# A change to a kernel

A Trainium2 kernel in raw Bass for eight cores. Each change is traced through the code before it is run; then its result is given, and at the end why.

## The inputs

From the reference program:

~~~python
kernel_name = 'mk_seq_postln_d1_jaxref_1024_1dc81e'
def setup_inputs(seed: int = 0):
    np.random.seed(seed)
    _w = jnp.asarray
    def _L0_attn_setup():
        import jax, jax.numpy as jnp
        import numpy as np
        N_HEADS = 16
        CHUNK = 128
        def _phi(x):
            return jax.nn.elu(x) + 1.0
        key = jax.random.key(seed)
        ks = jax.random.split(key, 5)
        d = 1024
        scale = (2.0 / (d + d)) ** 0.5
        W = lambda k: jax.random.normal(k, (d, d), jnp.float32) * scale
        return {'x': jax.random.normal(ks[0], (4, 4096, d), jnp.float32), 'Wq': W(ks[1]), 'bq': jnp.zeros((d,), jnp.float32), 'Wk': W(ks[2]), 'bk': jnp.zeros((d,), jnp.float32), 'Wv': W(ks[3]), 'bv': jnp.zeros((d,), jnp.float32), 'Wo': W(ks[4]), 'bo': jnp.zeros((d,), jnp.float32)}
    _L0_attn_in = _L0_attn_setup()
    def _L0_ffn_setup():
        import jax, jax.numpy as jnp
        import numpy as np
        TOP_K = 2
        key = jax.random.key(seed)
        k1, k2, k3 = jax.random.split(key, 3)
        B, S, H, E = (4, 2048, 1024, 8)
        x = jax.random.normal(k1, (B, S, H), dtype=jnp.float32)
        gate_w = jax.random.normal(k2, (E, H), dtype=jnp.float32) / np.sqrt(H)
        gate_b = jnp.zeros((E,), dtype=jnp.float32)
        expert_w = jax.random.normal(k3, (E, H, H), dtype=jnp.float32) / np.sqrt(H)
        expert_b = jnp.zeros((E, H), dtype=jnp.float32)
        return {'x': x, 'gate_w': gate_w, 'gate_b': gate_b, 'expert_w': expert_w, 'expert_b': expert_b}
    _L0_ffn_in = _L0_ffn_setup()
    _d = {
        "L0_attn_x": _L0_attn_in["x"],
        "L0_attn_Wq": _L0_attn_in["Wq"],
        "L0_attn_bq": _L0_attn_in["bq"],
        "L0_attn_Wk": _L0_attn_in["Wk"],
        "L0_attn_bk": _L0_attn_in["bk"],
        "L0_attn_Wv": _L0_attn_in["Wv"],
        "L0_attn_bv": _L0_attn_in["bv"],
        "L0_attn_Wo": _L0_attn_in["Wo"],
        "L0_attn_bo": _L0_attn_in["bo"],
        "L0_ffn_gate_w": _L0_ffn_in["gate_w"],
        "L0_ffn_gate_b": _L0_ffn_in["gate_b"],
        "L0_ffn_expert_w": _L0_ffn_in["expert_w"],
        "L0_ffn_expert_b": _L0_ffn_in["expert_b"],
    }
    _x0 = _d["L0_attn_x"]
    _d["L0_attn_x"] = jax.random.normal(jax.random.fold_in(jax.random.key(seed), 1), (8, 4096, 1024), dtype=_x0.dtype)
    del _x0
    return _d
~~~

## The kernel

This version passes the check below.

~~~python
import numpy as np
from contextlib import ExitStack
import concourse.bass as bass
import concourse.mybir as mybir
from concourse.bass_utils import run_bass_kernel_spmd
F32 = mybir.dt.float32
BF16 = mybir.dt.bfloat16
I32 = mybir.dt.int32
U32 = mybir.dt.uint32
AF = mybir.ActivationFunctionType
ALU = mybir.AluOpType
AX = mybir.AxisListType
S = 4096
DM = 1024
NE = 8
KB = 8
NCH = 32
NSC = 8
CAP = 4096
NROW = NE * CAP + 128
NT = 39
NDYN = 31
FW = 1048
F_TOK, F_POS, F_GATE = 1040, 1041, 1043
BW = 1056
OOB = 1 << 20
EPS = 1e-5
W_AT = 16512
ORDER = [0, 1, 2, 4, 5, 6, 3, 7]
C_TRI, C_IOTA, C_B16, C_B32, C_P, C_T1 = 0, 128, 144, 160, 176, 177
C_BQ, C_BK, C_BV, C_GB, C_GW, C_TOK = 178, 186, 194, 202, 210, 274
C_N = 306
class Streams:
    def __init__(self, nc, es):
        self.nc = nc
        self.es = es
        self.q = {k: [] for k in ("PE", "DVE", "ACT", "POOL", "SP")}
        self.sem = {}
        self.seen = {k: {} for k in self.q}
    def _sem(self, name):
        if name not in self.sem:
            self.sem[name] = [self.es.enter_context(self.nc.semaphore(name)), 0]
        return self.sem[name]
    def wait(self, eng, *toks):
        for tok in toks:
            if tok is None or tok[1] <= 0:
                continue
            name, val = tok
            if self.seen[eng].get(name, 0) >= val:
                continue
            self.seen[eng][name] = val
            h = self._sem(name)[0]
            self.q[eng].append(lambda e, h=h, v=val: e.wait_ge(h, v))
    def op(self, eng, fn, inc=None, k=1):
        if inc is None:
            self.q[eng].append(fn)
            return None
        s = self._sem(inc)
        s[1] += k
        h = s[0]
        self.q[eng].append(lambda e, fn=fn, h=h, k=k: fn(e).then_inc(h, k))
        return (inc, s[1])
    def last(self, name):
        return (name, self._sem(name)[1])
def build():
    nc = bass.Bass("TRN2", target_bir_lowering=False)
    ext = lambda n, sh, d=F32: nc.dram_tensor(n, sh, d, kind="ExternalInput").ap()
    dx = ext("x", [S, DM])
    dxt = ext("xt", [NSC, 128, KB, 512])
    dw = [ext(n, [128, KB, DM]) for n in ("wq", "wk", "wv", "wo")]
    dew = ext("ew", [NE, 128, KB, DM])
    deb = ext("eb", [NE, DM])
    dbo = ext("bo", [128, DM])
    dcb = ext("cb", [128, C_N])
    dcc = ext("cc", [128, 256])
    dout = nc.dram_tensor("out", [S, DM], F32, kind="ExternalOutput").ap()
    drm = lambda n, sh, d: nc.dram_tensor(n, sh, d, kind="Internal").ap()
    escr = drm("escr", [NE, 128, KB * DM], BF16)
    xs = drm("xs", [NROW, BW], BF16)
    xfd = drm("xfd", [NROW, FW], F32)
    y2d = drm("y2d", [S, DM], F32)
    es = ExitStack()
    sb = lambda n, sh, d: es.enter_context(nc.sbuf_tensor(n, sh, d))
    W = [sb(f"W{k}", [128, 8 * DM], BF16) for k in range(KB)]
    wcol = lambda m, k, c0, n: W[k][:, m * DM + c0: m * DM + c0 + n]
    xt = [[wcol(4, k, j * 512, 512) for k in range(KB)] for j in range(2)]
    qt = [[wcol(5, f, j * 512, 512) for f in range(KB)] for j in range(2)]
    kt = [[wcol(6, f, j * 512, 512) for f in range(KB)] for j in range(2)]
    msc = [[wcol(7, 2 * j + hf, 0, 1024) for hf in range(2)] for j in range(2)]
    attn = [wcol(7, 4 + j, 0, 1024) for j in range(2)]
    attnT = [wcol(7, 6 + j, 0, 1024) for j in range(2)]
    AR = sb("AR", [128, 18144], F32)
    ar_at = [0]
    def area(n, d=F32):
        per = 1 if d == F32 else 2
        lo = ar_at[0] * per
        ar_at[0] += n // per
        return (AR[:] if d == F32 else AR[:].bitcast(d))[:, lo:lo + n]
    vext_t = area(8320, BF16)
    vext = lambda j, c: vext_t[:, j * 4160 + c * 1040: j * 4160 + (c + 1) * 1040]
    tmp = area(2048)
    x0c = [area(1024) for j in range(2)]
    ktm = [area(1024, BF16) for j in range(2)]
    x1b = [area(BW, BF16) for j in range(3)]
    x1T = [area(1024, BF16) for j in range(2)]
    cbc = area(1024)
    S_b = [area(1040, BF16) for j in range(2)]
    xf = [area(FW) for j in range(4)][::-1]
    padt = xf[3]
    ar_end = ar_at[0]
    ar_at[0] = 0
    NXT, NXF, NY = 6, 8, 4
    xTb = [area(1024, BF16) for j in range(NXT)]
    XF = [area(FW) for j in range(NXF)]
    Y = [area(1024) for j in range(NY)]
    xb = [area(1040, BF16) for j in range(2)]
    assert ar_end == 18144 and ar_at[0] <= ar_end - FW
    S_f = sb("S_f", [128, 520], F32)
    cb = sb("cbs", [128, C_N], F32)
    id_b = sb("id_b", [128, 128], BF16)
    stri_b = sb("stri_b", [128, 128], BF16)
    ones_b = sb("ones_b", [128, 128], BF16)
    gw_b = sb("gw_b", [128, 64], BF16)
    eb16 = sb("eb16", [16, 1024], BF16)
    tok_i = sb("tok_i", [128, 32], I32)
    acc16 = [sb(f"acc16{j}", [128, 16], BF16) for j in range(2)]
    lnst = [sb(f"lnst{j}", [128, 12], F32) for j in range(3)]
    mnv = [sb(f"mnv{j}", [128, 2], F32) for j in range(3)]
    rstd = [sb(f"rstd{j}", [128, 1], F32) for j in range(3)]
    nmr = [sb(f"nmr{j}", [128, 1], F32) for j in range(3)]
    epst = sb("epst", [128, 1], F32)
    nht = sb("nht", [128, 1], F32)
    rden = [sb(f"rden{j}", [128, 16], F32) for j in range(2)]
    lg = [sb(f"lg{j}", [128, 8], F32) for j in range(2)]
    ngm = [sb(f"ngm{j}", [128, 1], F32) for j in range(2)]
    eg = [sb(f"eg{j}", [128, 8], F32) for j in range(2)]
    sg = [sb(f"sg{j}", [128, 1], F32) for j in range(2)]
    rg = [sb(f"rg{j}", [128, 1], F32) for j in range(2)]
    t8 = [sb(f"t8{j}", [128, 8], F32) for j in range(2)]
    ix8 = [sb(f"ix8{j}", [128, 8], U32) for j in range(2)]
    ixf = [sb(f"ixf{j}", [128, 2], F32) for j in range(2)]
    oh = [sb(f"oh{j}", [128, 16], BF16) for j in range(2)]
    pr = [sb(f"pr{j}", [128, 16], F32) for j in range(2)]
    wT = [sb(f"wT{j}", [16, 128], BF16) for j in range(2)]
    st16 = lambda i: S_f[:, i * 16:(i + 1) * 16]
    st16i = lambda i: S_f[:].bitcast(I32)[:, i * 16:(i + 1) * 16]
    nf, cum, le, len_, pp, pidx = [st16(i) for i in range(6)]
    ni, nx, up, pad_i = [st16i(i) for i in range(6, 10)]
    ecol, scol = S_f[:, 160:162], S_f[:, 162:164]
    tab = S_f[:].bitcast(I32)[:, 164:168]
    PS = es.enter_context(nc.psum_tensor("PS", [128, 4096], F32))
    PSB = PS[:].bitcast(BF16)
    bank = lambda b, n=512: PS[:, b * 512: b * 512 + n]
    bankb = lambda b: PSB[:, b * 1024:(b + 1) * 1024]
    Q = Streams(nc, es)
    bfree = {b: [] for b in range(8)}
    ring = [0]
    def take():
        b = 4 + ring[0] % 4
        ring[0] += 1
        Q.wait("PE", *bfree[b])
        return b
    def dma(eng, sem, out, in_):
        return Q.op(eng, lambda e: e.dma_start(out, in_), inc=sem, k=16)
    limits = {}
    def limit(e, n):
        if n not in limits:
            r = e.alloc_register(f"limit{n}")
            e.reg_mov(r, n)
            limits[n] = r
        return limits[n]
    def scatter(sem, out, idx, in_, last):
        return Q.op("POOL", lambda e: e.indirect_dma_start(
            out=out, out_offset=bass.IndirectOffsetOnAxis(ap=idx, axis=0),
            in_=in_, in_offset=None, bounds_check=limit(e, last), oob_is_err=False),
            inc=sem, k=16)
    def gather(sem, out, in_, idx, last):
        return Q.op("POOL", lambda e: e.indirect_dma_start(
            out=out, out_offset=None, in_=in_,
            in_offset=bass.IndirectOffsetOnAxis(ap=idx, axis=0),
            bounds_check=limit(e, last), oob_is_err=False), inc=sem, k=16)
    v_cb = dma("SP", "dcb", cb[:], dcb)
    v_bo = dma("SP", "dbo", cbc, dbo)
    dma("POOL", "dcc", id_b[:], dcc[:, 0:128])
    v_cc = dma("POOL", "dcc", stri_b[:], dcc[:, 128:256])
    first = [None] * KB
    for k in range(KB):
        dma("POOL", f"dq{k}", xt[0][k], dxt[0, :, k, :])
        first[k] = dma("POOL", f"dq{k}", wcol(0, k, 0, DM), dw[0][:, k, :])
    xt_tok = {0: None}
    def load_xt(s, free):
        Q.wait("POOL", *free)
        j = s % 2
        for k in range(KB):
            xt_tok[s] = dma("POOL", f"dxt{j}", xt[j][k], dxt[s, :, k, :])
    load_xt(1, [])
    for k in range(KB):
        wk_tok = dma("POOL", "dk", wcol(1, k, 0, DM), dw[1][:, k, :])
    for k in range(KB):
        wv_tok = dma("POOL", "dv", wcol(2, k, 0, DM), dw[2][:, k, :])
    for k in range(KB):
        wo_tok = dma("POOL", "dwo", wcol(3, k, 0, DM), dw[3][:, k, :])
    dma("POOL", "deb", eb16[0:8, :], deb)
    v_eb = dma("POOL", "deb", eb16[8:16, :], deb)
    Q.op("DVE", lambda e: e.memset(vext_t, 1.0), inc="cdv")
    Q.op("DVE", lambda e: e.memset(S_f[:], 0.0), inc="cdv")
    Q.op("DVE", lambda e: e.memset(S_b[0], 0.0), inc="cdv")
    Q.op("DVE", lambda e: e.memset(S_b[1], 0.0), inc="cdv")
    Q.op("DVE", lambda e: e.memset(ones_b[:], 1.0), inc="cdv")
    Q.op("DVE", lambda e: e.memset(epst[:], EPS), inc="cdv")
    Q.op("DVE", lambda e: e.memset(nht[:], -0.5), inc="cdv")
    def make_pad(tile):
        v0 = Q.op("DVE", lambda e: e.memset(tile, 0.0), inc="cdv")
        Q.wait("DVE", v0)
        Q.op("DVE", lambda e: e.memset(tile.bitcast(I32)[:, 512:513], OOB), inc="cdv")
        return Q.op("DVE", lambda e: e.memset(
            tile.bitcast(I32)[:, F_TOK:F_TOK + 1], OOB), inc="cdv")
    v_pad = make_pad(padt)
    for j in range(3):
        v_pad = Q.op("DVE", lambda e, j=j: e.memset(x1b[j][:, 1024:BW], 0.0), inc="cdv")
        v_pad = Q.op("DVE", lambda e, j=j: e.memset(xf[j][:, 1024:FW], 0.0), inc="cdv")
    Q.wait("DVE", v_cb)
    Q.op("DVE", lambda e: e.tensor_copy(gw_b[:], cb[:, C_GW:C_GW + 64]), inc="cdv")
    Q.op("DVE", lambda e: e.tensor_copy(tok_i[:], cb[:, C_TOK:C_TOK + 32]), inc="cdv")
    v_const = Q.op("DVE", lambda e: e.tensor_copy(
        acc16[0][:], cb[:, C_B32:C_B32 + 16]), inc="cdv")
    v_bvb = Q.op("DVE", lambda e: e.tensor_copy(
        x1b[0][:, 0:1024].rearrange("p (k m) -> p k m", m=128),
        cb[:, C_BV:C_BV + 8].unsqueeze(2).broadcast_to([128, 8, 128])), inc="cdv")
    acc_tok = [v_const, None]
    Q.wait("ACT", v_cb)
    Q.wait("PE", v_const, v_cc)
    Q.wait("ACT", v_const)
    Q.wait("POOL", v_const)
    zb0 = padt.bitcast(BF16)[:, 0:BW]
    ini_tok = [None]
    def init_rows(e_i, after):
        r = slice(e_i * CAP, e_i * CAP + 128)
        Q.wait("SP", v_pad, after)
        dma("SP", "dini", xs[r, :], zb0)
        ini_tok[0] = dma("SP", "dini", xfd[r, :], padt)
        xf_free[3] = [ini_tok[0]]
    qt_tok = [[None] * KB, [None] * KB]
    kt_tok = [[None] * KB, [None] * KB]
    qt_free = [[], []]
    kt_free = [[], []]
    v_tok = [[[None, None] for _ in range(4)] for _ in range(2)]
    v_free = [[[] for _ in range(4)] for _ in range(2)]
    et_free = [None, None]
    et_n = [0]
    unit_done = {}
    def unit_mm(s, u, b, k):
        j = s % 2
        if u < 16:
            m, f = u // 8, u % 8
            lt = wcol(m, k, f * 128, 128)
            rh = xt[j][k]
        else:
            c, hh = (u - 16) // 2, u % 2
            lt = xt[j][k][:, c * 128:(c + 1) * 128]
            rh = wcol(2, k, hh * 512, 512)
        return Q.op("PE", lambda e: e.matmul(bank(b), lt, rh, start=(k == 0),
                                             stop=(k == KB - 1)),
                    inc="cpe" if k == KB - 1 else None)
    def unit_out(s, u, b, vpe):
        j = s % 2
        unit_done[(s, u)] = vpe
        if u < 16:
            m, f = u // 8, u % 8
            dst = (qt, kt)[m][j][f]
            bc = cb[:, (C_BQ, C_BK)[m] + f:(C_BQ, C_BK)[m] + f + 1]
            i = et_n[0] % 2
            et_n[0] += 1
            e1 = tmp[:, i * 1024:i * 1024 + 512]
            e2 = tmp[:, i * 1024 + 512:(i + 1) * 1024]
            Q.wait("ACT", vpe, et_free[i])
            Q.op("ACT", lambda e: e.activation(e1, bank(b), AF.Exp, bias=bc), inc="cac")
            va = Q.op("ACT", lambda e: e.activation(e2, bank(b), AF.Relu, bias=bc),
                      inc="cac")
            bfree[b] = [va]
            Q.wait("DVE", va, *(qt_free, kt_free)[m][j])
            vd = Q.op("DVE", lambda e: e.scalar_tensor_tensor(
                dst, e1, 1.0, e2, ALU.min, ALU.add), inc="cdv")
            et_free[i] = vd
            (qt_tok, kt_tok)[m][j][f] = vd
        else:
            c, hh = (u - 16) // 2, u % 2
            dst = vext(j, c)[:, hh * 520:(hh + 1) * 520].rearrange(
                "p (h w) -> p h w", w=65)[:, :, 0:64]
            Q.wait("ACT", vpe, *v_free[j][c])
            va = Q.op("ACT", lambda e: e.activation(
                dst, bank(b).rearrange("p (h w) -> p h w", w=64), AF.Copy), inc="cac")
            bfree[b] = [va]
            v_tok[j][c][hh] = va
    def unit(s, u):
        b = take()
        Q.wait("PE", xt_tok[s])
        vpe = None
        for k in range(KB):
            vpe = unit_mm(s, u, b, k)
        unit_out(s, u, b, vpe)
    done = [None] * 8
    for k in range(KB):
        Q.wait("PE", first[k])
        for i in range(8):
            done[i] = unit_mm(0, i, i, k)
    for i in range(8):
        unit_out(0, i, i, done[i])
    for s, us, tok in ((1, range(0, 8), xt_tok[1]), (0, range(8, 16), wk_tok),
                       (0, range(16, 18), wv_tok)):
        Q.wait("PE", tok)
        for u in us:
            i = u % 8
            Q.wait("PE", *bfree[i])
            for k in range(KB):
                vpe = unit_mm(s, u, i, k)
            unit_out(s, u, i, vpe)
    Id = id_b[:]
    ktm_tok, ktm_free = [None, None], [None, None]
    msc_tok, msc_free = [[None, None], [None, None]], [None, None]
    attn_tok, attn_free = [None, None], [None, None]
    attnT_tok, attnT_free = [None, None], [None, None]
    sb_tok = {}
    sf_tok = [None, None]
    sb_free = [None, None]
    rden_tok = [None, None]
    x0_set, x0_free = {}, [None, None]
    x0_add = {}
    res_tok, bn_tok, ln_tok, x1b_tok = {}, {}, {}, {}
    xf_free = [[], [], [], []]
    x1b_free = [[], [], []]
    x1T_tok, x1T_free = {}, [None, None]
    gate_tok, oh_tok, fac_tok = {}, {}, {}
    small_free = [[], []]
    pos_tok, meta_tok = {}, {}
    oh_free = [[], []]
    def preset_x0(g):
        Q.wait("SP", x0_free[g % 2], c_tok[0])
        x0_set[g] = dma("SP", f"dc{g % 2}", x0c[g % 2], cbc)
    def add_x0(g):
        Q.wait("POOL", x0_set[g])
        x0_add[g] = Q.op("POOL", lambda e: e.dma_start(
            x0c[g % 2], dx[g * 128:(g + 1) * 128, :], accum_op=ALU.add),
            inc=f"dx{g % 2}", k=16)
    def stage_kt(g):
        p, c, j = (g // 4) % 2, g % 4, g % 2
        b = take()
        vpe = None
        for f in range(KB):
            Q.wait("PE", kt_tok[p][f])
            vpe = Q.op("PE", lambda e, f=f: e.transpose(
                bankb(b)[:, f * 128:(f + 1) * 128],
                kt[p][f][:, c * 128:(c + 1) * 128], Id),
                inc="cpe" if f == KB - 1 else None)
        Q.wait("DVE", vpe, ktm_free[j])
        ktm_tok[j] = Q.op("DVE", lambda e: e.tensor_copy(ktm[j], bankb(b)), inc="cdv")
        bfree[b] = [ktm_tok[j]]
    def stage_scores(g):
        p, c, j = (g // 4) % 2, g % 4, g % 2
        done = [None, None]
        for hf in range(2):
            Q.wait("PE", *bfree[2 * hf], *bfree[2 * hf + 1])
            for jj in range(4):
                f = hf * 4 + jj
                Q.wait("PE", qt_tok[p][f], kt_tok[p][f])
                for par in range(2):
                    r = slice(par * 64, par * 64 + 64)
                    cc = slice(c * 128, (c + 1) * 128)
                    o = PS[:, (2 * hf + par) * 512 + jj * 128:
                           (2 * hf + par) * 512 + (jj + 1) * 128]
                    done[hf] = Q.op("PE", lambda e, o=o, r=r, cc=cc, f=f: e.matmul(
                        o, kt[p][f][r, cc], qt[p][f][r, cc], start=True, stop=True),
                        inc="cpe" if (jj, par) == (3, 1) else None)
        for hf in range(2):
            Q.wait("DVE", done[hf], msc_free[j])
            msc_tok[j][hf] = Q.op("DVE", lambda e, hf=hf: e.tensor_tensor(
                msc[j][hf].rearrange("p (h w) -> p h w", w=128),
                PS[:, hf * 1024:(hf + 1) * 1024].rearrange("p (h w) -> p h w", w=128),
                cb[:, C_TRI:C_TRI + 128].unsqueeze(1).broadcast_to([128, 8, 128]),
                ALU.mult), inc="cdv")
            bfree[2 * hf] = bfree[2 * hf + 1] = [msc_tok[j][hf]]
        if c == 3:
            kt_free[p] = [done[1]]
    def stage_numden(g):
        p, c, j = (g // 4) % 2, g % 4, g % 2
        Sb = S_b[(g + 1) % 2]
        vx = vext(p, c)
        if g > 0:
            Q.wait("PE", *sb_tok[g - 1])
        vnd = None
        for hf in range(2):
            Q.wait("PE", msc_tok[j][hf], *v_tok[p][c])
            Q.wait("PE", *bfree[2 * hf], *bfree[2 * hf + 1])
            for jj in range(4):
                f = hf * 4 + jj
                col = (2 * hf + jj // 2) * 512 + (jj % 2) * 130
                qp = qt[p][f][:, c * 128:(c + 1) * 128]
                Q.op("PE", lambda e, col=col, qp=qp, f=f: e.matmul(
                    PS[:, col:col + 130], qp, Sb[:, f * 130:(f + 1) * 130],
                    start=True, stop=False))
                for par in range(2):
                    h = 2 * f + par
                    mc = par * 512 + jj * 128
                    vnd = Q.op("PE", lambda e, col=col, par=par, h=h, mc=mc, hf=hf: e.matmul(
                        PS[:, col + par * 65: col + par * 65 + 65],
                        msc[j][hf][:, mc:mc + 128], vx[:, h * 65:(h + 1) * 65],
                        start=False, stop=(par == 1)),
                        inc="cpe" if (hf, jj, par) == (1, 3, 1) else None)
        msc_free[j] = vnd
        sb_free[(g + 1) % 2] = vnd
        if c == 3:
            qt_free[p] = [vnd]
        num = PS[:, 0:2048].rearrange("p (b w) -> p b w", w=512)[:, :, 0:260].rearrange(
            "p b (h w) -> p b h w", w=65)
        Q.wait("DVE", vnd, rden_tok[j])
        vr = Q.op("DVE", lambda e: e.reciprocal(
            rden[j][:].rearrange("p (b h w) -> p b h w", h=4, w=1),
            num[:, :, :, 64:65]), inc="cdv")
        Q.wait("DVE", vr, attn_free[j])
        vd = Q.op("DVE", lambda e: e.tensor_tensor(
            attn[j].rearrange("p (b h w) -> p b h w", h=4, w=64),
            num[:, :, :, 0:64],
            rden[j][:].rearrange("p (b h w) -> p b h w", h=4, w=1).broadcast_to(
                [128, 4, 4, 64]), ALU.mult), inc="cdv")
        attn_tok[j] = vd
        for b in range(4):
            bfree[b] = [vd]
    def stage_state(g):
        p, c, j = (g // 4) % 2, g % 4, g % 2
        vx = vext(p, c)
        Q.wait("PE", ktm_tok[j], *v_tok[p][c])
        vpe = None
        for hf in range(2):
            b = take()
            for jj in range(4):
                for par in range(2):
                    h = hf * 8 + 2 * jj + par
                    vpe = Q.op("PE", lambda e, b=b, jj=jj, par=par, h=h: e.matmul(
                        PS[par * 64:par * 64 + 64, b * 512 + jj * 65: b * 512 + jj * 65 + 65],
                        ktm[j][:, h * 64:(h + 1) * 64], vx[:, h * 65:(h + 1) * 65],
                        start=True, stop=True),
                        inc="cpe" if (jj, par) == (3, 1) else None)
            sl = slice(hf * 260, hf * 260 + 260)
            Q.wait("DVE", vpe, sf_tok[hf], *(sb_tok[g - 1] if g > 0 else []))
            sf_tok[hf] = Q.op("DVE", lambda e, b=b, sl=sl: e.tensor_tensor(
                S_f[:, sl], bank(b, 260), S_f[:, sl], ALU.add), inc="cdv")
            bfree[b] = [sf_tok[hf]]
        ktm_free[j] = vpe
        v_free[p][c] = [vpe]
        out = []
        for par in range(2):
            r = slice(par * 64, par * 64 + 64)
            Q.wait("ACT", *sf_tok, sb_free[j])
            out.append(Q.op("ACT", lambda e, r=r, par=par: e.activation(
                S_b[j][r, :].rearrange("p (f w) -> p f w", w=130)[:, :, par * 65:par * 65 + 65],
                S_f[r, :].rearrange("p (f w) -> p f w", w=65), AF.Copy), inc="cac"))
        sb_tok[g] = out
    def stage_attnT(g):
        j = g % 2
        b = take()
        Q.wait("PE", attn_tok[j])
        vpe = None
        for f in range(KB):
            vpe = Q.op("PE", lambda e, f=f: e.transpose(
                bankb(b)[:, f * 128:(f + 1) * 128],
                attn[j][:, f * 128:(f + 1) * 128], Id),
                inc="cpe" if f == KB - 1 else None)
        attn_free[j] = vpe
        Q.wait("ACT", vpe, attnT_free[j])
        attnT_tok[j] = Q.op("ACT", lambda e: e.activation(attnT[j], bankb(b), AF.Copy),
                            inc="cac")
        bfree[b] = [attnT_tok[j]]
    def stage_oproj(g):
        j, x, y = g % 2, g % 4, g % 3
        Q.wait("PE", attnT_tok[j], wo_tok)
        vb = None
        for hh in range(2):
            b = take()
            vpe = None
            for k in range(KB):
                vpe = Q.op("PE", lambda e, b=b, k=k, hh=hh: e.matmul(
                    bank(b), attnT[j][:, k * 128:(k + 1) * 128],
                    wcol(3, k, hh * 512, 512),
                    start=(k == 0), stop=(k == KB - 1)),
                    inc="cpe" if k == KB - 1 else None)
            sl = slice(hh * 512, (hh + 1) * 512)
            Q.wait("DVE", vpe, x0_add[g], *xf_free[x])
            vr = Q.op("DVE", lambda e, b=b, sl=sl: e.tensor_tensor(
                xf[x][:, sl], bank(b), x0c[j][:, sl], ALU.add), inc="cdv")
            bfree[b] = [vr]
            Q.wait("DVE", vr)
            vb = Q.op("DVE", lambda e, sl=sl, hh=hh: e.bn_stats(
                lnst[y][:, hh * 6:(hh + 1) * 6], xf[x][:, sl]), inc="cdv")
            x0_free[j] = vr
        attnT_free[j] = vpe
        Q.wait("DVE", vb)
        va = Q.op("DVE", lambda e: e.bn_aggr(mnv[y][:], lnst[y][:]), inc="cdv")
        Q.wait("POOL", va)
        ve = Q.op("POOL", lambda e: e.tensor_tensor(
            rstd[y][:], mnv[y][:, 1:2], epst[:], ALU.add), inc="cpl")
        Q.wait("POOL", ve)
        vp = Q.op("POOL", lambda e: e.tensor_tensor(
            rstd[y][:], rstd[y][:], nht[:], ALU.pow), inc="cpl")
        Q.wait("POOL", vp)
        res_tok[g] = Q.op("POOL", lambda e: e.tensor_scalar(
            nmr[y][:], mnv[y][:, 0:1], rstd[y][:, 0:1], -1.0, ALU.mult, op1=ALU.mult),
            inc="cpl")
    def stage_ln(g):
        x, y, z = g % 4, g % 3, g % 3
        val = xf[x][:, 0:1024]
        Q.wait("ACT", res_tok[g], *x1b_free[z])
        x1b_tok[g] = Q.op("ACT", lambda e: e.activation(
            x1b[z][:, 0:1024], val, AF.Identity, bias=nmr[y][:, 0:1],
            scale=rstd[y][:, 0:1]), inc="cac")
        Q.wait("ACT", x1b_tok[g])
        ln_tok[g] = Q.op("ACT", lambda e: e.activation(
            val, val, AF.Identity, bias=nmr[y][:, 0:1], scale=rstd[y][:, 0:1]),
            inc="cac")
    def stage_x1T(g):
        x, j = g % 3, g % 2
        b = take()
        Q.wait("PE", x1b_tok[g])
        vpe = None
        for f in range(KB):
            vpe = Q.op("PE", lambda e, f=f: e.transpose(
                bankb(b)[:, f * 128:(f + 1) * 128],
                x1b[x][:, f * 128:(f + 1) * 128], Id),
                inc="cpe" if f == KB - 1 else None)
        x1b_free[x] = [vpe]
        Q.wait("ACT", vpe, x1T_free[j])
        x1T_tok[g] = Q.op("ACT", lambda e: e.activation(x1T[j], bankb(b), AF.Copy),
                          inc="cac")
        bfree[b] = [x1T_tok[g]]
    def stage_gate(g):
        j = g % 2
        b = take()
        Q.wait("PE", x1T_tok[g])
        vpe = None
        for k in range(KB):
            vpe = Q.op("PE", lambda e, k=k: e.matmul(
                bank(b, 8), x1T[j][:, k * 128:(k + 1) * 128],
                gw_b[:, k * 8:(k + 1) * 8], start=(k == 0), stop=(k == KB - 1)),
                inc="cpe" if k == KB - 1 else None)
        x1T_free[j] = vpe
        Q.wait("DVE", vpe, *small_free[j])
        vl = Q.op("DVE", lambda e: e.tensor_tensor(
            lg[j][:], bank(b, 8), cb[:, C_GB:C_GB + 8], ALU.add), inc="cdv")
        bfree[b] = [vl]
        Q.wait("DVE", vl)
        vm = Q.op("DVE", lambda e: e.reduce_max(ngm[j][:], lg[j][:], AX.X, negate=True),
                  inc="cdv")
        Q.wait("ACT", vm)
        gate_tok[g] = Q.op("ACT", lambda e: e.activation(
            eg[j][:], lg[j][:], AF.Exp, bias=ngm[j][:, 0:1], accum_out=sg[j][:]),
            inc="cac")
    def stage_top2(g):
        j, x = g % 2, g % 4
        Q.wait("DVE", gate_tok[g])
        vr = Q.op("DVE", lambda e: e.reciprocal(rg[j][:], sg[j][:]), inc="cdv")
        vt = Q.op("DVE", lambda e: e.max(t8[j][:], eg[j][:]), inc="cdv")
        Q.wait("DVE", vr, vt)
        vi = Q.op("DVE", lambda e: e.max_index(ix8[j][:], t8[j][:], eg[j][:]), inc="cdv")
        vg = Q.op("DVE", lambda e: e.tensor_scalar(
            xf[x][:, F_GATE:F_GATE + 2], t8[j][:, 0:2], rg[j][:, 0:1], None, ALU.mult),
            inc="cdv")
        Q.wait("DVE", vi)
        vf = Q.op("DVE", lambda e: e.tensor_copy(ixf[j][:], ix8[j][:, 0:2]), inc="cdv")
        Q.wait("DVE", vf, *oh_free[j])
        vo = Q.op("DVE", lambda e: e.tensor_tensor(
            oh[j][:].rearrange("p (l e) -> p l e", e=8),
            cb[:, C_IOTA:C_IOTA + 16].rearrange("p (l e) -> p l e", e=8),
            ixf[j][:].unsqueeze(2).broadcast_to([128, 2, 8]), ALU.is_equal), inc="cdv")
        oh_tok[g] = vo
        Q.wait("DVE", vo)
        fac_tok[g] = Q.op("DVE", lambda e: e.tensor_tensor(
            xf[x][:, 1024:1040].rearrange("p (l e) -> p l e", e=8),
            oh[j][:].rearrange("p (l e) -> p l e", e=8),
            t8[j][:, 0:2].unsqueeze(2).broadcast_to([128, 2, 8]), ALU.mult), inc="cdv")
        small_free[j] = [fac_tok[g], vg]
    def stage_rank(g):
        j, x = g % 2, g % 4
        b = take()
        Q.wait("PE", oh_tok[g], acc_tok[j])
        Q.op("PE", lambda e: e.matmul(bank(b, 16), stri_b[:], oh[j][:],
                                      start=True, stop=False))
        vpe = Q.op("PE", lambda e: e.matmul(bank(b, 16), ones_b[:], acc16[j][:],
                                            start=False, stop=True), inc="cpe")
        Q.wait("DVE", acc_tok[j], oh_tok[g], acc_free[1 - j])
        acc_tok[1 - j] = Q.op("DVE", lambda e: e.tensor_tensor(
            acc16[1 - j][:], acc16[j][:], oh[j][:], ALU.add), inc="cdv")
        acc_free[j] = vpe
        Q.wait("DVE", vpe, meta_tok[g])
        vp = Q.op("DVE", lambda e: e.tensor_tensor(
            pr[j][:], bank(b, 16), oh[j][:], ALU.mult), inc="cdv")
        bfree[b] = [vp]
        oh_free[j] = [vpe]
        Q.wait("DVE", vp)
        vq = Q.op("DVE", lambda e: e.tensor_reduce(
            ixf[j][:], pr[j][:].rearrange("p (l e) -> p l e", e=8), AX.X, ALU.add),
            inc="cdv")
        Q.wait("DVE", vq)
        pos_tok[g] = Q.op("DVE", lambda e: e.tensor_copy(
            xf[x].bitcast(I32)[:, F_POS:F_POS + 2], ixf[j][:]), inc="cdv")
    def stage_meta(g):
        x, z = g % 4, g % 3
        Q.wait("POOL", *xf_free[x])
        Q.op("POOL", lambda e: e.tensor_copy(
            xf[x].bitcast(I32)[:, F_TOK:F_TOK + 1], tok_i[:, g:g + 1]), inc="cpl")
        Q.wait("POOL", *x1b_free[z])
        meta_tok[g] = Q.op("POOL", lambda e: e.tensor_copy(
            x1b[z].bitcast(I32)[:, 512:513], tok_i[:, g:g + 1]), inc="cpl")
    def stage_scatter(g):
        x, z = g % 4, g % 3
        xi = xf[x].bitcast(I32)
        Q.wait("POOL", ini_tok[0], pos_tok[g], x1b_tok[g], meta_tok[g])
        v1 = scatter(f"dsb{z}", xs, xi[:, F_POS + 1:F_POS + 2], x1b[z], NE * CAP - 1)
        Q.wait("POOL", ln_tok[g], fac_tok[g])
        v2 = scatter(f"dsf{x}", xfd, xi[:, F_POS:F_POS + 1], xf[x], NE * CAP - 1)
        x1b_free[z] = x1b_free[z] + [v1]
        xf_free[x] = [v1, v2]
    acc_free = [None, None]
    cast_n = [0]
    def cast_expert(n):
        for _ in range(n):
            i = cast_n[0]
            if i >= NE * KB:
                return
            cast_n[0] += 1
            e_i, k = i // KB, i % KB
            dma("POOL", "des", escr[e_i, :, k * 1024:(k + 1) * 1024], dew[e_i, :, k, :])
    c_tok = [None]
    def make_c():
        Q.wait("PE", v_bvb, wo_tok)
        Q.wait("DVE", v_bo)
        vd = None
        for hh in range(2):
            b = take()
            for k in range(KB):
                vpe = Q.op("PE", lambda e, b=b, k=k, hh=hh: e.matmul(
                    bank(b), x1b[0][:, k * 128:(k + 1) * 128],
                    wcol(3, k, hh * 512, 512),
                    start=(k == 0), stop=(k == KB - 1)),
                    inc="cpe" if k == KB - 1 else None)
            sl = slice(hh * 512, (hh + 1) * 512)
            Q.wait("DVE", vpe)
            vd = Q.op("DVE", lambda e, b=b, sl=sl: e.tensor_tensor(
                cbc[:, sl], bank(b), cbc[:, sl], ALU.add), inc="cdv")
            bfree[b] = [vd]
        x1b_free[0] = [vpe]
        c_tok[0] = vd
    def units_of(g):
        s, c = g // 4, g % 4
        out = [(s, 18 + 2 * c), (s, 19 + 2 * c)] if c < 3 else []
        if s + 1 < NSC:
            out += ([(s + 1, 4 * c + i) for i in range(4)] if s else
                    [(s + 1, 8 + 2 * c + i) for i in range(2)])
            if c == 3:
                out += [(s + 1, 16), (s + 1, 17)]
        return out
    w_tok = {}
    def load_w(e_i, c0=0, n=DM):
        for k in range(KB):
            w_tok[e_i] = dma("SP", f"dw{e_i}", wcol(e_i, k, c0, n),
                             escr[e_i, :, k * DM + c0:k * DM + c0 + n])
    def load_experts(g):
        pe = Q.last("cpe")
        if g == NCH - 5:
            Q.wait("SP", Q.last("des"), pe)
            load_w(0)
        if g == NCH - 4:
            load_w(1)
        if g == NCH - 3:
            for e_i in (4, 5, 6):
                load_w(e_i, 0, 512)
        if g == NCH - 2:
            Q.wait("SP", unit_done[(NSC - 1, 23)])
            load_w(2)
            load_w(4, 512, 512)
        if g == NCH - 1:
            Q.wait("SP", sb_free[NCH % 2])
            for e_i in (5, 6):
                load_w(e_i, 512, 512)
        if g == NCH:
            Q.wait("SP", attnT_free[(NCH - 1) % 2])
            for e_i in (3, 7):
                load_w(e_i)
    for g in range(NCH + 3):
        s, c = g // 4, g % 4
        on = lambda n: 0 <= g - n < NCH
        units = iter(units_of(g) if on(0) else [])
        def nxt():
            for su in units:
                unit(*su)
                return
        late = g >= NCH - 4
        if on(1) and g >= NCH:
            stage_attnT(g - 1)
        if on(2):
            stage_ln(g - 2)
            stage_meta(g - 2)
        if on(3):
            stage_top2(g - 3)
        if on(1) and g >= NCH:
            stage_oproj(g - 1)
        if on(0):
            stage_kt(g)
            stage_scores(g)
        if g < 2:
            for e_i in range(5 * g, min(5 * g + 5, NE + 1)):
                init_rows(e_i, msc_tok[g % 2][1])
        if not late:
            nxt()
            if on(3):
                stage_rank(g - 3)
        if on(1) and g < NCH:
            stage_attnT(g - 1)
        nxt()
        if late:
            nxt()
        if on(2):
            stage_x1T(g - 2)
        if on(3):
            if late:
                stage_rank(g - 3)
            stage_scatter(g - 3)
        if on(0) and g > 0:
            add_x0(g)
        if on(0):
            stage_numden(g)
        nxt()
        if on(0) and g < NCH - 1:
            stage_state(g)
        if on(1) and g < NCH:
            stage_oproj(g - 1)
        if g == 0:
            make_c()
        nxt()
        if on(2):
            stage_gate(g - 2)
        nxt()
        nxt()
        if on(0) and c == 2 and s + 2 < NSC:
            load_xt(s + 2, [unit_done[(s, 23)]])
        if g == 0:
            preset_x0(0)
            add_x0(0)
        if g + 1 < NCH:
            preset_x0(g + 1)
        if on(0) and g >= 2:
            cast_expert(3)
        load_experts(g)
    assert cast_n[0] == NE * KB
    b = take()
    Q.wait("PE", acc_tok[NCH % 2])
    vt = Q.op("PE", lambda e: e.matmul(bank(b, 16), ones_b[:], acc16[NCH % 2][:],
                                       start=True, stop=True), inc="cpe")
    def dve(fn, *toks):
        Q.wait("DVE", *toks)
        return Q.op("DVE", fn, inc="cdv")
    Q.wait("DVE", *sb_tok[NCH - 2])
    P1 = cb[:, C_P:C_P + 1]
    B16 = cb[:, C_B16:C_B16 + 16]
    v3 = lambda t_: t_.rearrange("p (l e) -> p l e", e=8)
    v = dve(lambda e: e.tensor_tensor(nf, bank(b, 16), B16, ALU.subtract), vt)
    bfree[b] = [v]
    v_nf = v
    v = dve(lambda e: e.tensor_scalar(ni, nf, 1.0, -1.0, ALU.max, op1=ALU.add), v)
    v = dve(lambda e: e.tensor_scalar(nx, ni, 7, None, ALU.arith_shift_right), v)
    v_nx = v
    v = dve(lambda e: e.tensor_copy(v3(cum)[:, :, 0:1], v3(nx)[:, :, 0:1]), v)
    for i in range(1, 8):
        v = dve(lambda e, i=i: e.tensor_tensor(
            v3(cum)[:, :, i:i + 1], v3(cum)[:, :, i - 1:i], v3(nx)[:, :, i:i + 1],
            ALU.add), v)
    v = dve(lambda e: e.tensor_scalar(le, cum, P1, None, ALU.is_le), v)
    v1 = dve(lambda e: e.tensor_reduce(ecol, v3(le), AX.X, ALU.add), v)
    v = dve(lambda e: e.tensor_tensor(len_, le, nx, ALU.mult), v)
    v = dve(lambda e: e.tensor_reduce(scol, v3(len_), AX.X, ALU.add), v)
    v = dve(lambda e: e.tensor_scalar(
        scol, scol, -128.0, cb[:, C_T1:C_T1 + 1], ALU.mult, op1=ALU.add), v)
    v = dve(lambda e: e.scalar_tensor_tensor(
        scol, ecol, float(CAP), scol, ALU.mult, ALU.add), v, v1)
    dve(lambda e: e.tensor_scalar(tab[:, 0:2], scol, float(NE * CAP), None, ALU.min), v)
    v_tab = dve(lambda e: e.tensor_scalar(
        tab[:, 2:4], ecol, 7.0, float(DM), ALU.min, op1=ALU.mult), v1)
    v = dve(lambda e: e.tensor_scalar(up, nf, 127.0, None, ALU.add), v_nf)
    v = dve(lambda e: e.tensor_scalar(
        up, up, 7, 7, ALU.arith_shift_right, op1=ALU.logical_shift_left), v)
    v1 = dve(lambda e: e.tensor_scalar(pp, nf, P1, None, ALU.add), v_nf)
    v = dve(lambda e: e.tensor_tensor(pidx, pp, up, ALU.is_ge), v, v1)
    v1 = dve(lambda e: e.tensor_tensor(pp, pp, B16, ALU.add), v)
    v = dve(lambda e: e.scalar_tensor_tensor(
        pidx, nf, 128.0, pidx, ALU.is_lt, ALU.add), v)
    v_pi = dve(lambda e: e.scalar_tensor_tensor(
        pad_i, pidx, float(OOB), pp, ALU.mult, ALU.add), v, v1)
    Q.wait("DVE", *xf_free[0])
    v_pad = make_pad(xf[0])
    Q.wait("POOL", v_pi, v_pad)
    zb = xf[0].bitcast(BF16)[:, 0:BW]
    for e_i in range(NE):
        v_padn = scatter("dpn", xs, pad_i[:, 8 + e_i:9 + e_i], zb, NE * CAP - 1)
    tk = [ix8[j][:].bitcast(I32)[:, i:i + 1] for j in range(2) for i in range(3)]
    for name in ("dsb0", "dsb1", "dsb2", "dini"):
        Q.wait("SP", Q.last(name))
    for name in ("dsf0", "dsf1", "dsf2", "dsf3"):
        Q.wait("ACT", Q.last(name))
    Q.wait("ACT", Q.last("cpe"), Q.last("cpl"), Q.last("cdv"))
    fA = [Q.last(n) for n in ("dsf0", "dsf1", "dsf2", "dsf3", "cac", "cdv", "cpl")]
    xT_free = [[] for _ in range(NXT)]
    pair_free = {i: bfree[2 * i] + bfree[2 * i + 1] for i in range(4)}
    names = [0]
    def value(e, ap, top):
        names[0] += 1
        r = e.alloc_register(f"v{names[0]}")
        e.reg_load(r, ap)
        return e.snap(r, donate=True, min_val=0, max_val=top)
    def drop(e, exprs):
        vals = e.get_value_cache()
        for x in exprs:
            e.free_register(vals.lookup(x).val)
    def at_row(e, t, col, width, size, fn, start=0):
        if t < 8:
            r = ORDER[t] * CAP
            return fn(slice(r, r + 128))
        v = value(e, tab[t - 8:t - 7, col:col + 1], NE * CAP)
        ins = fn(bass.ds(v, 128))
        x = v * width + start if start else v * width
        drop(e, [x * size, x] + ([v * width] if start else []) + [v])
        return ins
    ring_of = lambda t, lst: (t if lst else t + NT) % NXT
    xT_tok = {}
    def expert_mm(t, lst, pi):
        i = ring_of(t, lst)
        Q.wait("PE", *pair_free[pi])
        Q.wait("PE", xT_tok[(t, lst)])
        if lst == 1:
            if t < 8:
                Q.wait("PE", w_tok[ORDER[t]])
        else:
            Q.wait("PE", wT_tok[t])
        if t >= 8:
            Q.wait("PE", v_tab)
        def run(e):
            v = None
            if t >= 8:
                v = value(e, tab[t - 8:t - 7, 2 + lst:3 + lst], 7 * DM)
            mm = None
            for hh in range(0 if lst else 2):
                e.matmul(bank(2 * pi + hh), wT[t % 2][:], eb16[:, hh * 512:hh * 512 + 512],
                         start=True, stop=False)
            for c in range(16):
                k, hh = c // 2, c % 2
                w = (wcol(ORDER[t], k, hh * 512, 512) if t < 8 else
                     W[k][:, bass.ds(v + hh * 512 if hh else v, 512)])
                mm = e.matmul(bank(2 * pi + hh), xTb[i][:, k * 128:(k + 1) * 128], w,
                              start=(lst == 1 and k == 0), stop=(k == KB - 1))
                if t >= 8:
                    x = v + 512 if hh else v
                    drop(e, [x * 2 + (W_AT + k * 16384)])
            if t >= 8:
                drop(e, [(v + 512) * 2, v + 512, v * 2, v])
            return mm
        vpe = Q.op("PE", run, inc="cpe")
        xT_free[i] = [vpe]
        return vpe
    y2_tok = [None] * NY
    tk_tok, tk_free = {}, [[] for _ in tk]
    def load_second(t):
        i = ring_of(t, 1)
        Q.wait("SP", *xT_free[i])
        if t >= 8:
            Q.wait("SP", v_tab, v_padn)
        xT_tok[(t, 1)] = Q.op("SP", lambda e: at_row(
            e, t, 1, BW, 2, lambda rows: e.dma_start_transpose(
                xTb[i].rearrange("p (k m) -> p k m", m=128), xs[rows, 0:1024])),
            inc=f"dT{i}", k=16)
        n = t % len(tk)
        Q.wait("SP", *tk_free[n])
        tk_tok[t] = Q.op("SP", lambda e: at_row(
            e, t, 1, BW // 2, 4, lambda rows: e.dma_start(
                tk[n], xs.bitcast(I32)[rows, 512:513],
                allow_slow_non_contiguous=True), 512), inc=f"dtk{n}", k=16)
    xf_tok, xf_out = {}, [None] * NXF
    def load_first(t):
        i = t % NXF
        Q.wait("SP", *fA, xf_out[i])
        if t >= 8:
            Q.wait("SP", v_tab, v_padf)
        xf_tok[t] = Q.op("SP", lambda e: at_row(
            e, t, 0, FW, 4, lambda rows: e.dma_start(XF[i], xfd[rows, :])),
            inc=f"df{i}", k=16)
    AHEAD, AHEADF = 5, 6
    for t in range(AHEAD):
        load_second(t)
    for t in range(NT):
        if t + AHEAD < NT:
            load_second(t + AHEAD)
        elif t + AHEAD - NT < AHEADF:
            load_first(t + AHEAD - NT)
        pi, i = t % 4, t % NY
        vpe = expert_mm(t, 1, pi)
        Q.wait("ACT", vpe, y2_tok[i])
        va = Q.op("ACT", lambda e, pi=pi, i=i: e.activation(
            Y[i], PS[:, pi * 1024:(pi + 1) * 1024], AF.Copy), inc="cac")
        pair_free[pi] = [va]
        Q.wait("POOL", va, tk_tok[t])
        y2_tok[i] = scatter(f"dy{i}", y2d, tk[t % len(tk)], Y[i], S - 1)
        tk_free[t % len(tk)] = [y2_tok[i]]
        if 4 <= t < 4 + NE:
            v_padf = scatter("dpf", xfd, pad_i[:, t - 4:t - 3], xf[0], NE * CAP - 1)
    for t in range(AHEAD, AHEADF):
        load_first(t)
    g_tok, g_free = {}, [None] * NY
    Q.wait("POOL", *y2_tok)
    xb_tok, xb_free = {}, [None, None]
    wT_tok = {}
    tb_free = pair_free[3]
    def gather_y2(t):
        i = t % NY
        Q.wait("POOL", xf_tok[t], g_free[i])
        g_tok[t] = gather(f"dg{i}", Y[i], y2d,
                          XF[t % NXF].bitcast(I32)[:, F_TOK:F_TOK + 1], S - 1)
    def cast_first(t):
        j = t % 2
        Q.wait("ACT", xf_tok[t], xb_free[j])
        xb_tok[t] = Q.op("ACT", lambda e: e.activation(
            xb[j], XF[t % NXF][:, 0:1040], AF.Copy), inc="cac")
    def turn_first(t):
        nonlocal tb_free
        j, i = t % 2, ring_of(t, 0)
        Q.wait("PE", xb_tok[t], *tb_free)
        Q.op("PE", lambda e: e.transpose(bankb(7)[0:16, 0:128], xb[j][:, 1024:1040], Id))
        for k in range(KB):
            vpe = Q.op("PE", lambda e, k=k: e.transpose(
                bankb(6)[:, k * 128:(k + 1) * 128], xb[j][:, k * 128:(k + 1) * 128], Id),
                inc="cpe" if k == KB - 1 else None)
        xb_free[j] = vpe
        Q.wait("ACT", vpe, *xT_free[i])
        xT_tok[(t, 0)] = Q.op("ACT", lambda e: e.activation(
            xTb[i], bankb(6), AF.Copy), inc="cac")
        Q.wait("DVE", vpe, *xT_free[ring_of(t - 2, 0)])
        wT_tok[t] = Q.op("DVE", lambda e: e.tensor_copy(
            wT[j][:], bankb(7)[0:16, 0:128]), inc="cdv")
        tb_free = [xT_tok[(t, 0)], wT_tok[t]]
    def put_out(t, vo):
        i = t % NXF
        Q.wait("POOL", vo)
        xf_out[i] = scatter(f"do{i}", dout, XF[i].bitcast(I32)[:, F_TOK:F_TOK + 1],
                            XF[i][:, 0:1024], S - 1)
    st_free = [None] * 3
    Q.wait("PE", v_eb)
    for t in range(3):
        gather_y2(t)
    cast_first(0)
    cast_first(1)
    turn_first(0)
    vn = None
    for t in range(NT + 1):
        if t + AHEADF < NT:
            load_first(t + AHEADF)
        if t + 3 < NT:
            gather_y2(t + 3)
        if t + 1 < NT:
            turn_first(t + 1)
        if t + 2 < NT:
            cast_first(t + 2)
        if t > 0:
            x, val = (t - 1) % 3, XF[(t - 1) % NXF][:, 0:1024]
            Q.wait("ACT", vn)
            vo = Q.op("ACT", lambda e, x=x, val=val: e.activation(
                val, val, AF.Identity, bias=nmr[x][:, 0:1], scale=rstd[x][:, 0:1]),
                inc="cac")
            st_free[x] = vo
            put_out(t - 1, vo)
        if t == NT:
            break
        pi, i, j, x = t % 3, t % NXF, t % NY, t % 3
        val = XF[i][:, 0:1024]
        vpe = expert_mm(t, 0, pi)
        Q.wait("DVE", g_tok[t], xf_tok[t], xb_tok[t])
        v1 = Q.op("DVE", lambda e, i=i, j=j, val=val: e.scalar_tensor_tensor(
            val, Y[j], XF[i][:, F_GATE + 1:F_GATE + 2], val, ALU.mult, ALU.add), inc="cdv")
        g_free[j] = v1
        Q.wait("DVE", vpe, v1)
        v2 = Q.op("DVE", lambda e, i=i, pi=pi, val=val: e.scalar_tensor_tensor(
            val, PS[:, pi * 1024:(pi + 1) * 1024], XF[i][:, F_GATE:F_GATE + 1], val,
            ALU.mult, ALU.add), inc="cdv")
        pair_free[pi] = [v2]
        Q.wait("DVE", v2, st_free[x])
        for hh in range(2):
            vb = Q.op("DVE", lambda e, i=i, x=x, hh=hh: e.bn_stats(
                lnst[x][:, hh * 6:(hh + 1) * 6], XF[i][:, hh * 512:(hh + 1) * 512]),
                inc="cdv")
        Q.wait("DVE", vb)
        va = Q.op("DVE", lambda e, x=x: e.bn_aggr(mnv[x][:], lnst[x][:]), inc="cdv")
        Q.wait("POOL", va, st_free[x])
        ve = Q.op("POOL", lambda e, x=x: e.tensor_tensor(
            rstd[x][:], mnv[x][:, 1:2], epst[:], ALU.add), inc="cpl")
        Q.wait("POOL", ve)
        vr = Q.op("POOL", lambda e, x=x: e.tensor_tensor(
            rstd[x][:], rstd[x][:], nht[:], ALU.pow), inc="cpl")
        Q.wait("POOL", vr)
        vn = Q.op("POOL", lambda e, x=x: e.tensor_scalar(
            nmr[x][:], mnv[x][:, 0:1], rstd[x][:, 0:1], -1.0, ALU.mult, op1=ALU.mult),
            inc="cpl")
    for i in range(NXF):
        Q.wait("POOL", Q.last(f"do{i}"))
    with nc.Block() as block:
        @block.tensor
        def _(eng):
            for f in Q.q["PE"]:
                f(eng)
        @block.vector
        def _(eng):
            for f in Q.q["DVE"]:
                f(eng)
        @block.scalar
        def _(eng):
            for f in Q.q["ACT"]:
                f(eng)
        @block.gpsimd
        def _(eng):
            for f in Q.q["POOL"]:
                f(eng)
        @block.sync
        def _(eng):
            for f in Q.q["SP"]:
                f(eng)
    es.close()
    return nc
def _prep_shared(inputs):
    f = np.float32
    a = lambda n: np.asarray(inputs[n], f)
    blk = lambda w: np.ascontiguousarray(w.T.reshape(KB, 128, DM).transpose(1, 0, 2))
    ew = a("L0_ffn_expert_w")
    cb = np.zeros((128, C_N), f)
    p = np.arange(128)
    cb[:, C_TRI:C_TRI + 128] = np.triu(np.ones((128, 128)))
    cb[:, C_IOTA:C_IOTA + 16] = np.tile(np.arange(8), 2)
    cb[:, C_B16:C_B16 + 16] = np.tile(np.arange(8) * CAP, 2)
    cb[:, C_B32:C_B32 + 16] = np.tile(np.arange(8) * (CAP // 128), 2)
    cb[:, C_P] = p
    cb[:, C_T1] = 128 * (p + 1)
    cb[:, C_BQ:C_BQ + 8] = a("L0_attn_bq").reshape(KB, 128).T
    cb[:, C_BK:C_BK + 8] = a("L0_attn_bk").reshape(KB, 128).T
    cb[:, C_BV:C_BV + 8] = a("L0_attn_bv").reshape(KB, 128).T
    cb[:, C_GB:C_GB + 8] = a("L0_ffn_gate_b")[None, :]
    cb[:, C_GW:C_GW + 64] = a("L0_ffn_gate_w").T.reshape(KB, 128, NE).transpose(
        1, 0, 2).reshape(128, 64)
    cb[:, C_TOK:C_TOK + 32] = np.arange(S).reshape(32, 128).T
    return {
        "wq": blk(a("L0_attn_Wq")), "wk": blk(a("L0_attn_Wk")),
        "wv": blk(a("L0_attn_Wv")), "wo": blk(a("L0_attn_Wo")),
        "ew": np.stack([blk(ew[i]) for i in range(NE)]),
        "eb": np.ascontiguousarray(a("L0_ffn_expert_b")),
        "bo": np.ascontiguousarray(np.broadcast_to(a("L0_attn_bo"), (128, DM))),
        "cb": cb,
        "cc": np.concatenate([np.eye(128, dtype=f),
                              np.triu(np.ones((128, 128), f), 1)], axis=1),
    }
def kernel(**inputs):
    x = np.asarray(inputs["L0_attn_x"], np.float32)
    sh = _prep_shared(inputs)
    nc = build()
    in_maps = []
    for i in range(8):
        m = dict(sh)
        m["x"] = np.ascontiguousarray(x[i])
        m["xt"] = np.ascontiguousarray(
            x[i].T.reshape(KB, 128, NSC, 512).transpose(2, 1, 0, 3))
        in_maps.append(m)
    res = run_bass_kernel_spmd(nc, in_maps, core_ids=list(range(8)))
    return np.stack([res.results[i]["out"] for i in range(8)], axis=0)
~~~

## The check

Each version is built for the chip and then run in the instruction-level simulator with its race detector on. The run must end, and the outputs must be finite and agree with the reference within bounds. A version can fail by a data race, a semaphore race, a deadlock, NaN or inf, wrong values, a read of memory that it has not written, or a refusal by the build. The simulator fills memory that was never written with NaN and refuses most reads of bytes that still belong to an earlier tile.

## Change 1, to the kernel above

~~~diff
--- before.py
+++ after.py
@@ -663,13 +663,13 @@
             w_tok[e_i] = dma("SP", f"dw{e_i}", wcol(e_i, k, c0, n),
                              escr[e_i, :, k * DM + c0:k * DM + c0 + n])
     def load_experts(g):
-        pe = Q.last("cpe")
+        if g == NCH - 6:
+            Q.wait("SP", Q.last("des"), unit_done[(NSC - 1, 7)])
+            load_w(0)
         if g == NCH - 5:
-            Q.wait("SP", Q.last("des"), pe)
-            load_w(0)
+            Q.wait("SP", unit_done[(NSC - 1, 15)], Q.last("cpe"))
+            load_w(1)
         if g == NCH - 4:
-            load_w(1)
-        if g == NCH - 3:
             for e_i in (4, 5, 6):
                 load_w(e_i, 0, 512)
         if g == NCH - 2:
@@ -680,10 +680,6 @@
             Q.wait("SP", sb_free[NCH % 2])
             for e_i in (5, 6):
                 load_w(e_i, 512, 512)
-        if g == NCH:
-            Q.wait("SP", attnT_free[(NCH - 1) % 2])
-            for e_i in (3, 7):
-                load_w(e_i)
     for g in range(NCH + 3):
         s, c = g // 4, g % 4
         on = lambda n: 0 <= g - n < NCH
@@ -802,9 +798,6 @@
     tk = [ix8[j][:].bitcast(I32)[:, i:i + 1] for j in range(2) for i in range(3)]
     for name in ("dsb0", "dsb1", "dsb2", "dini"):
         Q.wait("SP", Q.last(name))
-    for name in ("dsf0", "dsf1", "dsf2", "dsf3"):
-        Q.wait("ACT", Q.last(name))
-    Q.wait("ACT", Q.last("cpe"), Q.last("cpl"), Q.last("cdv"))
     fA = [Q.last(n) for n in ("dsf0", "dsf1", "dsf2", "dsf3", "cac", "cdv", "cpl")]
     xT_free = [[] for _ in range(NXT)]
     pair_free = {i: bfree[2 * i] + bfree[2 * i + 1] for i in range(4)}
@@ -890,15 +883,21 @@
             e, t, 0, FW, 4, lambda rows: e.dma_start(XF[i], xfd[rows, :])),
             inc=f"df{i}", k=16)
     AHEAD, AHEADF = 5, 6
+    Q.wait("SP", attnT_free[(NCH - 1) % 2], pos_tok[NCH - 1])
     for t in range(AHEAD):
         load_second(t)
+    for e_i in (3, 7):
+        load_w(e_i)
+    for name in ("dsf0", "dsf1", "dsf2", "dsf3"):
+        Q.wait("ACT", Q.last(name))
+    Q.wait("ACT", Q.last("cpe"), Q.last("cpl"), Q.last("cdv"))
     for t in range(NT):
+        pi, i = t % 4, t % NY
+        vpe = expert_mm(t, 1, pi)
         if t + AHEAD < NT:
             load_second(t + AHEAD)
-        elif t + AHEAD - NT < AHEADF:
-            load_first(t + AHEAD - NT)
-        pi, i = t % 4, t % NY
-        vpe = expert_mm(t, 1, pi)
+        if t >= 12 and t % 4 == 0 and (t - 12) // 4 < AHEADF:
+            load_first((t - 12) // 4)
         Q.wait("ACT", vpe, y2_tok[i])
         va = Q.op("ACT", lambda e, pi=pi, i=i: e.activation(
             Y[i], PS[:, pi * 1024:(pi + 1) * 1024], AF.Copy), inc="cac")
@@ -906,10 +905,9 @@
         Q.wait("POOL", va, tk_tok[t])
         y2_tok[i] = scatter(f"dy{i}", y2d, tk[t % len(tk)], Y[i], S - 1)
         tk_free[t % len(tk)] = [y2_tok[i]]
-        if 4 <= t < 4 + NE:
-            v_padf = scatter("dpf", xfd, pad_i[:, t - 4:t - 3], xf[0], NE * CAP - 1)
-    for t in range(AHEAD, AHEADF):
-        load_first(t)
+        if t >= 10 and t % 3 == 1 and (t - 10) // 3 < NE:
+            e_i = (t - 10) // 3
+            v_padf = scatter("dpf", xfd, pad_i[:, e_i:e_i + 1], xf[0], NE * CAP - 1)
     g_tok, g_free = {}, [None] * NY
     Q.wait("POOL", *y2_tok)
     xb_tok, xb_free = {}, [None, None]
~~~

### Trace

1. Diff, in order.
 - `load_experts`: `load_w(0)` moves to g=26, `load_w(1)` to g=27, and the first halves of slots 4, 5, 6 to g=28. The g=32 branch (slots 3, 7) goes.
 - The ACT waits on `dsf*`, `cpe`, `cpl`, `cdv` move down.
 - SP gains a wait on `attnT_free[1]` and `pos_tok[31]`. Five `load_second` calls follow, then `load_w(3)` and `load_w(7)`.
 - First expert loop: `expert_mm` comes before `load_second(t+5)`. `load_first` runs at t=12,16,..,32.
 - The `dpf` scatters move from t=4..11 to t=10,13,..,31, and the trailing `load_first(5)` loop goes.

2. g=26, `wcol(0)` = Wq. For g=24..27, `units_of` gives `(s + 1, 4 * c + i)` with s+1=7: u=0..3 at 24, 4..7 at 25, 8..11 at 26, 12..15 plus 16, 17 at 27. So `unit_done[(7,7)]` exists at g=26, and it is the last reader of Wq. PE matmuls complete in program order (the Trainium skill's TensorE page), so that token covers earlier units. For the source, `cast_expert(3)` starts at g=2 and 64 casts need 22 calls, ending at g=23. `Q.last("des")` is therefore 1024, the full count, and all of `escr` has landed.

3. g=27, `wcol(1)` = Wk. Six units need six `nxt()` calls. With `late` false there are six: before attnT, after it, after numden, after oproj, and two after gate. Unit (7,15) has been issued when `load_experts(27)` runs, so the key exists and covers the last Wk reader.

4. g=28, `load_w(e_i, 0, 512)` overwrites `xt[0]`, `qt[0]`, `kt[0]`. Is anything still reading them? Scope p=0 ends with g=27, and unit (6,23), the last reader of `xt[0]`, is at g=26. The newest SP wait on `cpe` is `Q.last("cpe")`, taken at the end of iteration 27, after `stage_numden(27)` and `stage_state(27)`. It covers `stage_kt`, `stage_scores` and numden of g=27. At g=28, p=1 and j=1 use the upper halves. DVE writes of `qt[0]` and `kt[0]` precede PE reads through `qt_tok`, `kt_tok`. `load_xt(6)` was issued at g=18 and PE consumed it through `xt_tok`. No conflicting access remains.

5. SP is in order: could the g=27 wait starve something? It sits after `preset_x0(28)`. It needs only PE work of iterations up to 27, whose x0 presets come earlier on SP. No cycle forms.

6. Slots 3 and 7 hold Wo and msc/attn/attnT. Their last readers are `stage_oproj(31)` for Wo and attnT, numden(31) for msc, and attnT's transposes for attn. `attnT_free[1]` is the cpe token of oproj(31), set at g=32, and it follows all of them on PE. The wait is before both loads. `w_tok[3]` and `w_tok[7]` are set before the loop, where `ORDER[6]`=3 and `ORDER[7]`=7 first read them. Dynamic tiles t>=8 follow all eight weight waits on PE.

7. The first five `load_second` calls write `xTb` (words 0..3071 of AR, over `vext_t` 0..4159) and `tk` inside `ix8`. The last vext reader is numden(31), before `attnT_free[1]`. The last `ix8` reader is the copy into `ixf` in top2(31). The later ops feeding `pos_tok[31]` wait on `vo`, which waited on `vf`. SP now waits for `pos_tok[31]` explicitly. The source `xs` rows are covered by the `dsb0..2` and `dini` waits, which stay above.

8. The ACT waits moved past SP emissions only. No ACT, PE, DVE or POOL operation is added between the old and new positions, so `Q.last` gives the same values, ahead of the first `Y` write.

9. Loop order. At t, `load_second(t+5)` uses ring slot (t+5)%6 = (t-1)%6, while `expert_mm(t)` changes only `xT_free[t%6]`. At t=0, slot 5 has an empty free list. At t=12, slot 5 (tile 17) waits for tile 11. At t=33, tile 38 goes to slot 2 and waits for tile 32. `tk` index n is the same (t-1)%6, freed by the scatter of iteration t-1. PE at t needs tile t, loaded at t-5, so no cycle arises. Each `dT` and `dtk` increment follows the consumption of its predecessor.

10. `load_first` indices: (12..32 step 4) gives 0..5, exactly six. t=36 gives 6 and is rejected. `XF` starts at word 3072; XF[5] ends at 9360. `xTb` ends at 3072 and `Y` is 11456..15551, so the running pass does not touch these words. Earlier contents are vext, tmp, x0c, ktm and the start of x1b[0]. They are covered by `fA` (all `dsf`, `cac`, `cdv`, `cpl`), the `dsb` waits and the cpe wait. `load_first` depends on nothing later.

11. Do `load_first(0..5)` collide with `dpf`? Both touch `xfd` and are unordered: `load_first(0)` at t=12 may overlap the scatter for expert 1 at t=13. Reads cover rows e*4096..+127. Pad indices are nf+e*4096+p, and `nf, 128.0, pidx, ALU.is_lt` adds OOB if nf<128. For nf>=128 the rows start at 128 or later. With nf=128, `up`=128 and pp>=up sends them all out. Row sets are disjoint, and out-of-range rows are dropped by `bounds_check`. A detector charging the whole tensor would also object to `dpn` on `xs` beside the first transposes, whose code is in the kernel that passes.

12. Dynamic first-choice tiles: `load_first(8)` is emitted in the second loop at t=2 and waits `v_padf`. The trips t=10..31 step 3 give e_i=0..7, so the token is the eighth, value 128, the sum of all. Name binding holds, because only t>=8 reads `v_padf`. The source `xf[0]` is words 17096..18143. `Y` and `xb` end at 16592, so late scatters still read intact zeros. `pad_i` in `S_f` is not rewritten.

13. Weighing: every moved load keeps a wait on its last reader, counts match, and no semaphore gains an ambiguous wait. The riskiest new access is the early `load_first` beside `dpf` on `xfd`; the `is_lt` line together with the first-128-row slices keeps the rows apart. Next is the early `xTb` write, closed by `Q.wait("SP", attnT_free[(NCH - 1) % 2], pos_tok[NCH - 1])`. The forecast is a pass, with residual doubt over how the detector treats indirect writes.

Verdict before the run: it passes the check (chance of passing: 88 in 100).

### Result

The version passed the check.

## Why change 1 passed

A near version failed with a data race:

~~~text
RaceCondition: Single-core race (core 0)
WRITE(AR) without proper synchronization with prior op READ(AR) which is PE instruction #4931, but this WRITE is only synchronized with PE instructions through #4928. The current op is SDMA packets on HWDGE queue of SP (qSPDynamicHW) engines 0,1,2,3,4,5,6,7,8,9,10,11,12,13,14,15 (#152 on engine 0).
Prior Instruction I-5579 :  PE Matmult out=[dt.float32@PS_set+512:[[4096, 128], [1, 512]]] in=[dt.bfloat16@W0_set+512:[[8192, 128], [1, 512]], dt.bfloat16@AR_set:[[36288, 128], [1, 128]]] start_tensor_calc=True stop_tensor_calc=False tile_size=(128, 128) tile_position=(0, 0) 
[cut]
~~~

From that version to this one:

~~~diff
--- before.py
+++ after.py
@@ -883,5 +883,5 @@
             e, t, 0, FW, 4, lambda rows: e.dma_start(XF[i], xfd[rows, :])),
             inc=f"df{i}", k=16)
-    AHEAD, AHEADF = 6, 6
+    AHEAD, AHEADF = 5, 6
     Q.wait("SP", attnT_free[(NCH - 1) % 2], pos_tok[NCH - 1])
     for t in range(AHEAD):
@@ -893,10 +893,10 @@
     Q.wait("ACT", Q.last("cpe"), Q.last("cpl"), Q.last("cdv"))
     for t in range(NT):
+        pi, i = t % 4, t % NY
+        vpe = expert_mm(t, 1, pi)
         if t + AHEAD < NT:
             load_second(t + AHEAD)
         if t >= 12 and t % 4 == 0 and (t - 12) // 4 < AHEADF:
             load_first((t - 12) // 4)
-        pi, i = t % 4, t % NY
-        vpe = expert_mm(t, 1, pi)
         Q.wait("ACT", vpe, y2_tok[i])
         va = Q.op("ACT", lambda e, pi=pi, i=i: e.activation(
~~~

The tightest reuse is in the second-choice ring, which has `NXT` = 6 `xTb` slots and six `tk` columns. With `AHEAD` = 5, trip t issues tile t+5, whose slot is (t-1)%6. `expert_mm(t-1)` has already stored its token in `xT_free`, so `Q.wait("SP", *xT_free[i])` holds the transpose back. The matching scatter has likewise filled `tk_free`.

The near version used 6 and called `load_second` before `expert_mm`. On trip 0, tile 6 took slot 0 while `xT_free[0]` was still empty, so its wait did nothing.

The message fits that pair. The prior read is at `AR_set`, the start of slot 0, with `W0_set+512` and `PS_set+512`: the k=0, hh=1 matmul of tile 0. The writer is an SP queue DMA synchronized only through PE #4928, against read #4931. The writer is likely tile 6's transpose, since the message does not name its tile.

Restoring 5 suffices for both rings in either loop order. Reordering alone at 6 would give `xTb` its token but leave `tk_free[0]` empty until the later scatter (not run). The rule comes from the code: a reload's wait must be built after its slot's reader has recorded a token.

On a chip. No chip run of this version is shown, and a pass in the simulator leaves that open.

The trace in hindsight. The forecast was right. Step 9 decided it: it worked out slot (t+5)%6 = (t-1)%6 and found the reader's token for both `xTb` and `tk`.

Step 7 is false where it says the first five calls "write `xTb` (words 0..3071 of AR". Each slot takes 512 words, so five calls fill slots 0..4, words 0..2559; slot 5 is filled by tile 5 on trip 0. Its closure by the last vext reader is unaffected.

The pass settles the doubt in steps 11 and 13: the checker accepted `load_first` beside the `dpf` scatters on `xfd`.

To carry over. When a prefetch distance or the order of load and consumer changes in a ring, compute the reused slot on the first trip and check that its last reader has already stored the token the load waits on, for every ring the load fills (here `xTb` and `tk`).
